# A change to a kernel

A Trainium2 kernel in Tile for eight cores. Each change is traced through the code before it is run; then its result is given, and at the end why.

## The inputs

From the reference program:

~~~python
kernel_name = 'mk_adj_preln_d4_adj_r2_9d6167'
~~~

The reference program's inputs, by name, type and shape, before any split over the cores:

~~~text
x: bfloat16 [4096, 128]
adj: bfloat16 [4096, 4096]
L0_gnn_t: bfloat16 [1]
L0_gnn_alpha: bfloat16 [1]
L0_gnn_W: bfloat16 [128, 128]
L0_gnn_b: bfloat16 [128]
L1_gnn_ff0_w: bfloat16 [2, 128, 128]
L1_gnn_ff1_w: bfloat16 [2, 128, 128]
L1_gnn_attn_w: bfloat16 [2, 256]
L1_gnn_g1: bfloat16 [128]
L1_gnn_b1: bfloat16 [128]
L1_gnn_g2: bfloat16 [128]
L1_gnn_b2: bfloat16 [128]
L2_gnn_cmt_weight: bfloat16 [4096]
L2_gnn_W: bfloat16 [128, 128]
L2_gnn_a: bfloat16 [256]
~~~

## The kernel

This version passes the check below. Lines that stand in the diff are not repeated here, as marked.

~~~python
from concourse import mybir
import concourse.bass as bass
BF = mybir.dt.bfloat16
F32 = mybir.dt.float32
ALU = mybir.AluOpType
# ... lines 6 to 32 stand in the diff
        aw = sb.tile([128, 2, 2], BF, name="aw")
# ... lines 34 to 86 stand in the diff
            T.transpose(p[:], ff0[:, k, :], ident[:])
            S.copy(R[:, 0:128], p[:])
# ... lines 89 to 326 stand in the diff
~~~

## The check

Each version is built for the chip and then run in the instruction-level simulator with its race detector on. The run must end, and the outputs must be finite and agree with the reference within bounds. A version can fail by a data race, a semaphore race, a deadlock, NaN or inf, wrong values, a read of memory that it has not written, or a refusal by the build. The simulator fills memory that was never written with NaN and refuses most reads of bytes that still belong to an earlier tile. Tile gives a tile its slot at its first write; tiles of one tag take their slots in the order in which the code first writes them, while other ready work may be reordered; a deadlock over slots is found when the kernel is built.

## Change 1, to the kernel above

~~~diff
--- before.py
+++ after.py
@@ -6,27 +6,45 @@
 ACT = mybir.ActivationFunctionType
 GROUPS = [list(range(8))]
 PW = 132
+BIG = 1e30
+SYNC = mybir.DependencyInfo(mybir.DependencyClass.Sync, mybir.DependencyReason.DATA)
 def input_shard_spec():
-    return {}
+    return {"x": (("core_a", "core_b", "hbm"), None)}
 def kernel(tc, ins, outs):
     nc = tc.nc
     V, S, G, T = nc.vector, nc.scalar, nc.gpsimd, nc.tensor
     adj, x = ins["adj"], ins["x"]
-    pid = nc.sync.partition_id()
     with tc.sbuf_pool(name="sb", bufs=1) as sb, tc.sbuf_pool(name="wk", bufs=2) as wk, \
-            tc.psum_pool(name="pacc", bufs=1) as pacc, tc.psum_pool(name="pm", bufs=2) as pm:
+            tc.psum_pool(name="pacc", bufs=1) as pacc, tc.psum_pool(name="pm", bufs=4) as pm:
+        def bank(dt=F32, n=512):
+            return pm.tile([128, n], dt, name="bank")
+        def acc4():
+            return pacc.tile([128, 4, 512], F32, name="acc4")
         x_own = sb.tile([128, 4, 128], BF, name="x_own")
-        nc.sync.dma_start(out=x_own[:], in_=x[bass.ds(pid * 512, 512), :].rearrange("(p q) f -> p q f", q=4))
+        nc.scalar.dma_start(out=x_own[:], in_=x[:, :].rearrange("(p q) f -> p q f", q=4))
+        w0 = sb.tile([128, 128], BF, name="w0")
+        nc.scalar.dma_start(out=w0[:], in_=ins["L0_gnn_W"][:, :])
+        pid = nc.sync.partition_id()
         A = sb.tile([128, 4, 4096], BF, name="A", tag="A")
         arow = adj[bass.ds(pid * 512, 512), :].rearrange("(p q) c -> p q c", q=4)
-        for c in range(4):
-            nc.sync.dma_start(out=A[:, :, c * 1024:(c + 1) * 1024], in_=arow[:, :, c * 1024:(c + 1) * 1024])
+        a_dma = [nc.sync.dma_start(out=A[:, :, c * 512:(c + 1) * 512], in_=arow[:, :, c * 512:(c + 1) * 512]) for c in range(8)]
         ccol = adj[:, bass.ds(pid * 512, 512)].rearrange("(r p q) c -> r p q c", r=8, q=4)
+        bb = sb.tile([128, 128], BF, name="bb")
+        nc.scalar.dma_start(out=bb[:], in_=ins["L0_gnn_b"][:].unsqueeze(0).broadcast_to((128, 128)))
+        al = sb.tile([128, 1], BF, name="al")
+        nc.scalar.dma_start(out=al[:], in_=ins["L0_gnn_alpha"][:].unsqueeze(0).broadcast_to((128, 1)))
+        ident = sb.tile([128, 128], BF, name="ident")
+        V.memset(ident[:], 0.0)
+        G.affine_select(out=ident[:], in_=ident[:], pattern=[[-1, 128]], compare_op=ALU.not_equal, fill=1.0, base=0, channel_multiplier=1)
+        cst = sb.tile([128, 4], F32, name="cst")
+        V.memset(cst[:, 0:1], 1e-5)
+        V.memset(cst[:, 1:2], 1e-10)
+        V.memset(cst[:, 2:3], -1.0)
+        eps, eps2, m1 = cst[:, 0:1], cst[:, 1:2], cst[:, 2:3]
         def load_small(ap, shape, name):
             t = sb.tile(shape, BF, name=name)
-            nc.scalar.dma_start(out=t[:], in_=ap)
+            nc.gpsimd.dma_start(out=t[:], in_=ap)
             return t
-        w0 = load_small(ins["L0_gnn_W"][:, :], [128, 128], "w0")
         ff0 = load_small(ins["L1_gnn_ff0_w"][:, :, :].rearrange("k o f -> o k f"), [128, 2, 128], "ff0")
         ff1 = load_small(ins["L1_gnn_ff1_w"][:, :, :].rearrange("k o f -> o k f"), [128, 2, 128], "ff1")
         w2 = load_small(ins["L2_gnn_W"][:, :], [128, 128], "w2")
@@ -34,53 +52,125 @@
         a2 = sb.tile([128, 2], BF, name="a2")
         gb = sb.tile([128, 4], BF, name="gb")
         with nc.allow_non_contiguous_dma(reason="tiny vectors"):
-            nc.scalar.dma_start(out=aw[:], in_=ins["L1_gnn_attn_w"][:, :].rearrange("k (s c) -> c k s", s=2))
-            nc.scalar.dma_start(out=a2[:], in_=ins["L2_gnn_a"][:].rearrange("(s c) -> c s", s=2))
+            nc.gpsimd.dma_start(out=aw[:], in_=ins["L1_gnn_attn_w"][:, :].rearrange("k (s c) -> c k s", s=2))
+            nc.gpsimd.dma_start(out=a2[:], in_=ins["L2_gnn_a"][:].rearrange("(s c) -> c s", s=2))
             for i, n in enumerate(["g1", "b1", "g2", "b2"]):
-                nc.scalar.dma_start(out=gb[:, i:i + 1], in_=ins["L1_gnn_" + n][:].unsqueeze(1))
-        b0row = sb.tile([1, 128], BF, name="b0row")
-        nc.scalar.dma_start(out=b0row[:], in_=ins["L0_gnn_b"][:].unsqueeze(0))
-        al = sb.tile([128, 1], BF, name="al")
-        nc.scalar.dma_start(out=al[:], in_=ins["L0_gnn_alpha"][:].unsqueeze(0).broadcast_to((128, 1)))
-        ident = sb.tile([128, 128], BF, name="ident")
-        V.memset(ident[:], 0.0)
-        G.affine_select(out=ident[:], in_=ident[:], pattern=[[-1, 128]], compare_op=ALU.not_equal, fill=1.0, base=0, channel_multiplier=1)
-        eps = sb.tile([128, 1], F32, name="eps")
-        V.memset(eps[:], 1e-5)
-        m1 = sb.tile([128, 1], F32, name="m1")
-        V.memset(m1[:], -1.0)
-        ones_row = sb.tile([1, 128], BF, name="ones_row")
-        V.memset(ones_row[:], 1.0)
-        al32 = sb.tile([128, 1], F32, name="al32")
-        V.tensor_copy(al32[:], al[:])
-        al1 = sb.tile([128, 1], F32, name="al1")
-        V.tensor_scalar(out=al1[:], in0=al32[:], scalar1=-1.0, scalar2=1.0, op0=ALU.mult, op1=ALU.add)
-        def bank(dt=F32, n=512):
-            return pm.tile([128, n], dt, name="bank")
-        def acc4():
-            return pacc.tile([128, 4, 512], F32, name="acc4")
-        def two():
-            return pacc.tile([128, 4, 256], F32, name="two")
+                nc.gpsimd.dma_start(out=gb[:, i:i + 1], in_=ins["L1_gnn_" + n][:].unsqueeze(1))
+        def bc(t):
+            return t.unsqueeze(2).broadcast_to((128, 4, 128))
+        def stats(src, mv, q):
+            st = wk.tile([128, 6], F32, name="st", bufs=4)
+            V.bn_stats(st[:], src)
+            V.bn_aggr(mv[:, q, :], st[:])
+        def send(ev, pay):
+            with tc.collective(replica_groups=GROUPS, shared_outs=[ev[:]], sems=1) as cc:
+                inc = cc.remote_dma_broadcast_einops(ev[:], pay, remote_sem=cc.sems[0], repeat="R p f -> S p R f")
+                cc.wait_inc(cc.sems[0], inc, acquire=[ev[:]])
+        def evset(name, w=PW, n=4):
+            return [sb.tile([128, 8, w], BF, name=f"{name}{i}", tag=f"ev{w}_{i}", bufs=2 if w == PW else 1) for i in range(n)]
+        def rsqrt(mvv, name, bias):
+            sd = wk.tile([128, 4], F32, name="sd")
+            S.activation(out=sd[:], in_=mvv, func=ACT.Sqrt, bias=bias, scale=1.0)
+            rs = sb.tile([128, 4], F32, name=name)
+            V.reciprocal(rs[:], sd[:])
+            return rs
+        p = bank(BF, 128)
+        T.transpose(p[:], w0[:], ident[:])
+        w0T = sb.tile([128, 128], BF, name="w0T")
+        S.copy(w0T[:], p[:])
+        al2 = sb.tile([128, 2], F32, name="al2")
+        V.tensor_copy(al2[:, 0:1], al[:])
+        V.tensor_scalar(out=al2[:, 1:2], in0=al2[:, 0:1], scalar1=-1.0, scalar2=1.0, op0=ALU.mult, op1=ALU.add)
+        ab = sb.tile([128, 2, 128], F32, name="ab")
+        V.tensor_scalar(out=ab[:, 0, :], in0=bb[:], scalar1=al2[:, 0:1], scalar2=None, op0=ALU.mult)
+        al1e = sb.tile([128, 1], F32, name="al1e")
+        V.tensor_scalar(out=al1e[:], in0=al2[:, 1:2], scalar1=1e-30, scalar2=None, op0=ALU.add)
+        V.tensor_scalar(out=ab[:, 1, :], in0=bb[:], scalar1=al1e[:], scalar2=None, op0=ALU.mult)
+        mv0 = sb.tile([128, 4, 2], F32, name="mv0")
+        g0 = sb.tile([128, 4, 128], BF, name="g0")
+        for q in range(4):
+            stats(x_own[:, q, :], mv0, q)
+            V.tensor_scalar(out=g0[:, q, :], in0=x_own[:, q, :], scalar1=mv0[:, q, 0:1], scalar2=0.0, op0=ALU.subtract, op1=ALU.max)
+        rs0 = rsqrt(mv0[:, :, 1], "rs0", eps)
+        ra = sb.tile([128, 2, 4], F32, name="ra")
+        V.tensor_scalar(out=ra[:, 0, :], in0=rs0[:], scalar1=al2[:, 0:1], scalar2=None, op0=ALU.mult)
+        V.tensor_scalar(out=ra[:, 1, :], in0=rs0[:], scalar1=al2[:, 1:2], scalar2=None, op0=ALU.mult)
+        pay0 = sb.tile([128, 4, PW], BF, name="pay0")
+        own0 = sb.tile([128, 4, PW], BF, name="own0")
+        V.tensor_copy(pay0[:, :, 128:129], al2[:, 0:1].unsqueeze(1).broadcast_to((128, 4, 1)))
+        V.tensor_copy(own0[:, :, 128:129], al1e[:].unsqueeze(1).broadcast_to((128, 4, 1)))
+        V.memset(pay0[:, :, 129:132], 0.0)
+        ev0 = evset("ev0")
+        pt = bank(BF, 512)
+        pv0 = bank()
+        for q in range(4):
+            T.transpose(pt[:, q * 128:(q + 1) * 128], g0[:, q, :], ident[:])
+        gT0 = sb.tile([128, 512], BF, name="gT0")
+        V.tensor_copy(gT0[:, 0:256], pt[:, 0:256])
+        S.copy(gT0[:, 256:512], pt[:, 256:512])
+        for q in range(4):
+            T.matmul(pv0[:, q * 128:(q + 1) * 128], gT0[:, q * 128:(q + 1) * 128], w0T[:], start=True, stop=True)
+        last = None
+        for q in range(4):
+            last = V.scalar_tensor_tensor(out=pay0[:, q, 0:128], in0=pv0[:, q * 128:(q + 1) * 128], scalar=ra[:, 0, q:q + 1], in1=ab[:, 0, :], op0=ALU.mult, op1=ALU.add)
+            send(ev0[q], pay0[:, q, :])
+            if q == 1:
+                for c in range(2, 8):
+                    tc.add_manual_dep(a_dma[c].ins, last.ins.name, SYNC, reason="broadcast first")
+        for q in range(4):
+            V.scalar_tensor_tensor(out=own0[:, q, 0:128], in0=pv0[:, q * 128:(q + 1) * 128], scalar=ra[:, 1, q:q + 1], in1=ab[:, 1, :], op0=ALU.mult, op1=ALU.add)
+        adjT = sb.tile([128, 32, 512], BF, name="adjT", tag="adjT")
+        maskT = sb.tile([128, 32, 512], BF, name="maskT")
+        Av = A[:].rearrange("i q (r p s) -> i q r s p", r=8, s=4)
+        o0 = acc4()
+        def l0_mm(r, qs, ss, first, stop):
+            for q in qs:
+                for s in ss:
+                    T.matmul(o0[:, q, 0:129], adjT[:, s * 8 + r, q * 128:(q + 1) * 128], ev0[s][:, r, 0:129], start=False, stop=stop and s == 3)
+        def l0_tr(r):
+            for s in range(4):
+                pb = bank(BF, 512)
+                for q in range(4):
+                    T.transpose(pb[:, q * 128:(q + 1) * 128], Av[:, q, r, s, :], ident[:])
+                if s % 2 == 0:
+                    V.tensor_copy(adjT[:, s * 8 + r, :], pb[:])
+                else:
+                    S.copy(adjT[:, s * 8 + r, :], pb[:])
+        LAG = 2
+        for r in range(8):
+            l0_tr(r)
+            if r == LAG:
+                for q in range(4):
+                    T.matmul(o0[:, q, 0:129], ident[:], own0[:, q, 0:129], start=True, stop=False)
+            if r >= LAG:
+                l0_mm(r - LAG, range(4), range(4), False, False)
+        for r in range(8 - LAG, 8):
+            l0_mm(r, range(4), range(4), False, r == 7)
         def tr(in_, name):
             p = bank(BF, 128)
             T.transpose(p[:], in_, ident[:])
             t = sb.tile([128, 128], BF, name=name)
             S.copy(t[:], p[:])
             return t
-        w0T = tr(w0[:], "w0T")
-        b0row4 = sb.tile([1, 4, 128], BF, name="b0row4")
-        V.tensor_copy(b0row4[:], b0row[:].unsqueeze(1).broadcast_to((1, 4, 128)))
         g32 = sb.tile([128, 4], F32, name="g32")
         V.tensor_copy(g32[:], gb[:])
         Lg = sb.tile([128, 128], BF, name="Lg")
-        V.memset(Lg[:], 0.0)
-        V.tensor_scalar(out=Lg[:], in0=ident[:], scalar1=g32[:, 0:1], scalar2=None, op0=ALU.mult)
-        row127 = sb.tile([128, 128], BF, name="row127")
-        V.tensor_scalar(out=row127[:], in0=ident[:, 127:128].broadcast_to((128, 128)), scalar1=g32[:, 0:1], scalar2=None, op0=ALU.mult)
-        V.tensor_sub(Lg[:], Lg[:], row127[:])
+        Lc = sb.tile([128, 128], BF, name="Lc")
+        tmpw = wk.tile([128, 128], F32, name="tmpw", bufs=1)
+        V.tensor_sub(tmpw[:], ident[:], ident[:, 127:128].broadcast_to((128, 128)))
+        V.tensor_scalar(out=Lg[:], in0=tmpw[:], scalar1=g32[:, 0:1], scalar2=None, op0=ALU.mult)
         V.tensor_copy(Lg[:, 127:128], gb[:, 1:2])
-        Wp, wsrep, ff1g, brow = [], [], [], []
-        wd = sb.tile([128, 2], BF, name="wd")
+        V.tensor_scalar(out=tmpw[:], in0=ident[:], scalar1=-1.0 / 128, scalar2=None, op0=ALU.add)
+        V.tensor_scalar(out=Lc[:], in0=tmpw[:], scalar1=g32[:, 0:1], scalar2=None, op0=ALU.mult)
+        C2 = sb.tile([128, 128], BF, name="C2")
+        V.tensor_copy(C2[:], tmpw[:])
+        b1rep = sb.tile([128, 128], BF, name="b1rep")
+        V.tensor_copy(b1rep[:], gb[:, 1:2].broadcast_to((128, 128)))
+        b2rep = sb.tile([128, 128], BF, name="b2rep")
+        V.tensor_copy(b2rep[:], gb[:, 3:4].broadcast_to((128, 128)))
+        Wp, ff1c, br1 = [], [], []
+        wc = sb.tile([128, 4], BF, name="wc")
+        gbias = sb.tile([128, 2], F32, name="gbias")
         for k in range(2):
             R = sb.tile([128, 130], BF, name=f"R{k}")
             p = bank(BF, 128)
@@ -89,238 +179,281 @@
             p = bank(F32, 2)
             T.matmul(p[:], ff0[:, k, :], aw[:, k, :], start=True, stop=True)
             V.tensor_copy(R[:, 128:130], p[:])
-            p = bank(F32, 130)
-            T.matmul(p[:], Lg[:], R[:], start=True, stop=True)
+            p = bank(F32, 128)
+            T.matmul(p[:], Lg[:], R[:, 0:128], start=True, stop=True)
             W = sb.tile([128, 129], BF, name=f"Wp{k}")
-            V.tensor_copy(W[:, 0:128], p[:, 0:128])
+            S.copy(W[:, 0:128], p[:])
             V.tensor_copy(W[:, 128:129], ident[:, 127:128])
             Wp.append(W)
-            ws = sb.tile([128, 128], BF, name=f"wsrep{k}")
-            V.tensor_copy(ws[:], p[:, 128:129].broadcast_to((128, 128)))
-            wsrep.append(ws)
-            V.tensor_copy(wd[:, k:k + 1], p[:, 129:130])
+            p = bank(F32, 4)
+            T.matmul(p[:, 0:2], Lc[:], R[:, 128:130], start=True, stop=True)
+            V.tensor_copy(wc[:, k:4:2], p[:, 1::-1] if False else p[:, 0:2])
+            p = bank(F32, 4)
+            T.matmul(p[:, 0:2], b1rep[:], R[:, 128:130], start=True, stop=True)
+            cs2 = wk.tile([128, 2], F32, name="cs2")
+            V.tensor_copy(cs2[:], p[:, 0:2])
+            V.tensor_tensor(out=gbias[:, k:k + 1], in0=cs2[:, 0:1], in1=cs2[:, 1:2], op=ALU.add)
             fT = tr(ff1[:, k, :], f"ff1T{k}")
-            f1 = sb.tile([128, 128], BF, name=f"ff1g{k}")
-            V.tensor_scalar(out=f1[:], in0=fT[:], scalar1=g32[:, 2:3], scalar2=None, op0=ALU.mult)
-            ff1g.append(f1)
+            fg = wk.tile([128, 128], BF, name="fg")
+            V.tensor_scalar(out=fg[:], in0=fT[:], scalar1=g32[:, 2:3], scalar2=None, op0=ALU.mult)
             p = bank(F32, 128)
-            T.matmul(p[0:1, :], gb[:, 3:4], fT[:], start=True, stop=True)
-            br = sb.tile([1, 4, 128], BF, name=f"brow{k}")
-            V.tensor_scalar(out=br[:], in0=p[0:1, :].unsqueeze(1).broadcast_to((1, 4, 128)), scalar1=1.0, scalar2=None, op0=ALU.add)
-            brow.append(br)
+            T.matmul(p[:], C2[:], fg[:], start=True, stop=True)
+            fc = sb.tile([128, 128], BF, name=f"ff1c{k}")
+            S.copy(fc[:], p[:])
+            ff1c.append(fc)
+            p = bank(F32, 128)
+            T.matmul(p[:], b2rep[:], fT[:], start=True, stop=True)
+            br = sb.tile([128, 128], F32, name=f"br{k}")
+            V.tensor_scalar(out=br[:], in0=p[:], scalar1=1.0, scalar2=None, op0=ALU.add)
+            br1.append(br)
+        V.tensor_scalar(out=gbias[:], in0=gbias[:], scalar1=-0.99, scalar2=None, op0=ALU.mult)
         w2T = tr(w2[:], "w2T")
-        W2 = sb.tile([128, 129], BF, name="W2")
+        W2 = sb.tile([128, 130], BF, name="W2")
         V.tensor_copy(W2[:, 0:128], w2[:])
         p = bank(F32, 2)
         T.matmul(p[:], w2T[:], a2[:], start=True, stop=True)
-        V.tensor_copy(W2[:, 128:129], p[:, 1:2])
-        ws2 = sb.tile([128, 128], BF, name="ws2")
-        V.tensor_copy(ws2[:], p[:, 0:1].broadcast_to((128, 128)))
-        def bc(t):
-            return t.unsqueeze(2).broadcast_to((128, 4, 128))
-        def ln(src, out, relu):
-            st = wk.tile([128, 4, 6], F32, name="st")
-            mv = wk.tile([128, 4, 2], F32, name="mv")
-            sd = wk.tile([128, 4], F32, name="sd")
-            rs = wk.tile([128, 4], F32, name="rs")
-            for q in range(4):
-                V.bn_stats(st[:, q, :], src[:, q, :])
-            for q in range(4):
-                V.bn_aggr(mv[:, q, :], st[:, q, :])
-            S.activation(out=sd[:], in_=mv[:, :, 1], func=ACT.Sqrt, bias=eps[:], scale=1.0)
-            V.reciprocal(rs[:], sd[:])
-            for q in range(4):
-                V.tensor_scalar(out=out[:, q, :], in0=src[:, q, :], scalar1=mv[:, q, 0:1], scalar2=rs[:, q:q + 1], op0=ALU.subtract, op1=ALU.mult)
-            if relu:
-                V.tensor_scalar(out=out, in0=out, scalar1=0.0, scalar2=None, op0=ALU.max)
-        def transpose4(src, name):
-            p = bank(BF, 512)
-            for q in range(4):
-                T.transpose(p[:, q * 128:(q + 1) * 128], src[:, q, :], ident[:])
-            t = sb.tile([128, 512], BF, name=name)
-            V.tensor_copy(t[:, 0:256], p[:, 0:256])
-            S.copy(t[:, 256:512], p[:, 256:512])
-            return t
-        def exchange(pays):
-            evs = [sb.tile([128, 8, 4 * pays[0].shape[2]], BF, name=f"ev{exchange.n}_{i}", tag="ev", bufs=3) for i in range(len(pays))]
-            exchange.n += 1
-            for ev, pay in zip(evs, pays):
-                with tc.collective(replica_groups=GROUPS, shared_outs=[ev[:]], sems=1) as cc:
-                    inc = cc.remote_dma_broadcast_einops(ev[:], pay[:].rearrange("p q f -> p (q f)"), remote_sem=cc.sems[0], repeat="R p f -> S p R f")
-                    cc.wait_inc(cc.sems[0], inc, acquire=[ev[:]])
-            return evs
-        exchange.n = 0
-        def recip_guard(src, n):
-            z = wk.tile([128, 4], F32, name="rg_z")
-            d = wk.tile([128, 4], F32, name="rg_d")
-            V.tensor_scalar(out=z[:], in0=src, scalar1=0.0, scalar2=None, op0=ALU.is_equal)
-            V.tensor_tensor(out=d[:], in0=src, in1=z[:], op=ALU.add)
-            V.reciprocal(d[:], d[:])
-            o = sb.tile([128, 4], F32, name=n)
-            V.tensor_tensor(out=o[:], in0=d[:], in1=z[:], op=ALU.subtract)
-            return o
-        pay0 = sb.tile([128, 4, PW], BF, name="pay0")
-        V.memset(pay0[:], 1.0)
-        ln(x_own[:], pay0[:, :, 0:128], True)
-        h0b = sb.tile([128, 4, 128], F32, name="h0b")
-        V.tensor_scalar(out=h0b[:], in0=pay0[:, :, 0:128], scalar1=al1[:], scalar2=None, op0=ALU.mult)
-        (ev0,) = exchange([pay0])
-        adjT = sb.tile([128, 32, 512], BF, name="adjT")
-        maskT = sb.tile([128, 32, 512], BF, name="maskT")
-        Av = A[:].rearrange("i q (r p s) -> i q r s p", r=8, s=4)
-        for r in range(8):
-            for s2 in range(2):
-                p = bank(BF, 1024)
-                for ds in range(2):
-                    for q in range(4):
-                        T.transpose(p[:, (ds * 4 + q) * 128:(ds * 4 + q + 1) * 128], Av[:, q, r, s2 * 2 + ds, :], ident[:])
-                dst = adjT[:, 4 * r + 2 * s2:4 * r + 2 * s2 + 2, :].rearrange("p a b -> p (a b)")
-                if s2 == 0:
-                    V.tensor_copy(dst, p[:])
-                else:
-                    S.copy(dst, p[:])
-            V.tensor_scalar(out=maskT[:, 4 * r:4 * r + 4, :], in0=adjT[:, 4 * r:4 * r + 4, :], scalar1=0.0, scalar2=None, op0=ALU.is_gt)
-        o0 = acc4()
-        for t in range(32):
-            for q in range(4):
-                T.matmul(o0[:, q, 0:129], adjT[:, t, q * 128:(q + 1) * 128], ev0[:, t // 4, (t % 4) * PW:(t % 4) * PW + 129], start=t == 0, stop=t == 31)
+        V.tensor_copy(W2[:, 128:130], p[:])
+        for s in range(4):
+            V.tensor_scalar(out=maskT[:, s * 8:s * 8 + 8, :], in0=adjT[:, s * 8:s * 8 + 8, :], scalar1=0.0, scalar2=None, op0=ALU.is_gt)
         vpid = nc.vector.partition_id()
         msave = sb.tile([128, 4, 512], BF, name="msave")
-        eye4 = wk.tile([128, 4, 512], BF, name="eye4", tag="Tt")
+        eye4 = wk.tile([128, 4, 512], BF, name="eye4", bufs=1)
         V.memset(eye4[:], 0.0)
         for q in range(4):
             V.tensor_copy(eye4[:, q, q * 128:(q + 1) * 128], ident[:])
-        V.tensor_copy(msave[:], maskT[:, bass.ds(vpid * 4, 4), :])
-        V.tensor_tensor(out=maskT[:, bass.ds(vpid * 4, 4), :], in0=msave[:], in1=eye4[:], op=ALU.max)
-        deg = wk.tile([128, 4], F32, name="deg")
-        V.tensor_scalar(out=deg[:], in0=o0[:, :, 128], scalar1=al32[:], scalar2=al1[:], op0=ALU.mult, op1=ALU.add)
-        dinv = recip_guard(deg[:], "dinv")
-        u32 = wk.tile([128, 4, 128], F32, name="u32", tag="fa")
-        V.scalar_tensor_tensor(out=u32[:], in0=o0[:, :, 0:128], scalar=al32[:], in1=h0b[:], op0=ALU.mult, op1=ALU.add)
-        u = wk.tile([128, 4, 128], BF, name="u", tag="ba")
-        V.tensor_tensor(out=u[:], in0=u32[:], in1=bc(dinv[:]), op=ALU.mult)
-        uT = transpose4(u[:], "uT")
-        y = bank()
-        for q in range(4):
-            T.matmul(y[:, q * 128:(q + 1) * 128], uT[:, q * 128:(q + 1) * 128], w0T[:], start=q == 0, stop=False, skip_group_check=True)
-        T.matmul(y[:], ones_row[:], b0row4[:].rearrange("p a b -> p (a b)"), start=False, stop=True, skip_group_check=True)
+        mview = maskT[:].rearrange("p (s r) i -> p s r i", s=4)
+        mown = mview[:, :, bass.ds(vpid, 1), :]
+        V.tensor_copy(msave[:].unsqueeze(2), mown)
+        V.tensor_tensor(out=mown, in0=msave[:].unsqueeze(2), in1=eye4[:].unsqueeze(2), op=ALU.max)
+        dinv = sb.tile([128, 4], F32, name="dinv")
         x1 = sb.tile([128, 4, 128], F32, name="x1")
-        V.scalar_tensor_tensor(out=x1[:], in0=y[:].rearrange("p (q f) -> p q f", q=4), scalar=0.0, in1=x_own[:], op0=ALU.max, op1=ALU.add)
-        h1 = sb.tile([128, 4, 128], BF, name="h1")
-        ln(x1[:], h1[:], True)
-        xt = sb.tile([128, 4, 128], BF, name="xt")
-        ln(h1[:], xt[:], False)
-        V.memset(xt[:, :, 127:128], 1.0)
-        xT = transpose4(xt[:], "xT")
-        pd = bank(F32, 8)
-        for q in range(4):
-            T.matmul(pd[:, 2 * q:2 * q + 2], xT[:, q * 128:(q + 1) * 128], wd[:], start=True, stop=True)
-        pdv = pd[:].rearrange("p (q k) -> p q k", k=2)
+        mv1 = sb.tile([128, 4, 2], F32, name="mv1")
+        mv1g = sb.tile([128, 4, 2], F32, name="mv1g")
+        g1 = sb.tile([128, 4, 128], BF, name="g1")
+        gT1 = sb.tile([128, 512], BF, name="gT1")
+        pt = bank(BF, 512)
+        pd = bank(F32, 16)
+        V.reciprocal(dinv[:], o0[:, :, 128])
+        for q in range(4):
+            t2 = wk.tile([128, 128], F32, name="t2")
+            S.activation(out=t2[:], in_=o0[:, q, 0:128], func=ACT.Relu, scale=dinv[:, q:q + 1])
+            V.tensor_tensor(out=x1[:, q, :], in0=t2[:], in1=x_own[:, q, :], op=ALU.add)
+            stats(x1[:, q, :], mv1, q)
+            V.tensor_scalar(out=g1[:, q, :], in0=x1[:, q, :], scalar1=mv1[:, q, 0:1], scalar2=0.0, op0=ALU.subtract, op1=ALU.max)
+            T.transpose(pt[:, q * 128:(q + 1) * 128], g1[:, q, :], ident[:])
+            S.copy(gT1[:, q * 128:(q + 1) * 128], pt[:, q * 128:(q + 1) * 128])
+            T.matmul(pd[:, 4 * q:4 * q + 4], gT1[:, q * 128:(q + 1) * 128], wc[:], start=True, stop=True)
+            stats(g1[:, q, :], mv1g, q)
+        wv = wk.tile([128, 4], F32, name="wv")
+        V.scalar_tensor_tensor(out=wv[:], in0=mv1[:, :, 1], scalar=1e-5, in1=mv1g[:, :, 1], op0=ALU.mult, op1=ALU.add)
+        r2 = rsqrt(wv[:], "r2", eps2)
+        ds = sb.tile([128, 4, 4], F32, name="ds")
+        V.tensor_tensor(out=ds[:], in0=pd[:].rearrange("p (q n) -> p q n", n=4), in1=r2[:].unsqueeze(2).broadcast_to((128, 4, 4)), op=ALU.mult)
+        pay1 = [sb.tile([128, 4, PW], BF, name=f"pay1_{k}") for k in range(2)]
         Fp = sb.tile([128, 4, 2], F32, name="Fp")
-        S.activation(out=Fp[:], in_=pdv, func=ACT.Exp, scale=0.01)
-        pays = []
-        for k in range(2):
-            pay = sb.tile([128, 4, PW], BF, name=f"pay1_{k}")
-            V.memset(pay[:], 0.0)
-            S.activation(out=pay[:, :, 128:129], in_=pdv[:, :, k:k + 1], func=ACT.Exp, scale=0.99)
-            V.tensor_tensor(out=pay[:, :, 0:128], in0=xt[:], in1=bc(Fp[:, :, k]), op=ALU.mult)
-            pays.append(pay)
+        S.activation(out=Fp[:], in_=ds[:, :, 2:4], func=ACT.Exp, scale=0.01)
+        rF = sb.tile([128, 4, 2], F32, name="rF")
+        V.tensor_tensor(out=rF[:], in0=Fp[:], in1=r2[:].unsqueeze(2).broadcast_to((128, 4, 2)), op=ALU.mult)
+        for k in range(2):
+            G.memset(pay1[k][:, :, 129:132], 0.0)
+            S.activation(out=pay1[k][:, :, 127:128], in_=Fp[:, :, k:k + 1], func=ACT.Copy)
+            S.activation(out=pay1[k][:, :, 128:129], in_=ds[:, :, 2 + k:3 + k], func=ACT.Exp, scale=0.99)
+        ev1 = [evset("ev1a"), evset("ev1b")]
+        Gc = sb.tile([128, 2, 4], BF, name="Gc")
+        for k in range(2):
+            S.activation(out=Gc[:, k, :], in_=ds[:, :, k], func=ACT.Exp, scale=-0.99, bias=gbias[:, k:k + 1])
+        for k in range(2):
+            for q in range(4):
+                V.tensor_scalar(out=pay1[k][:, q, 0:127], in0=g1[:, q, 0:127], scalar1=mv1g[:, q, 0:1], scalar2=rF[:, q, k:k + 1], op0=ALU.subtract, op1=ALU.mult)
+                send(ev1[k][q], pay1[k][:, q, :])
         Gk = []
         for k in range(2):
             ps = bank()
-            T.matmul(ps[:], wsrep[k][:], xT[:], start=True, stop=True)
+            for q in range(4):
+                T.matmul(ps[:, q * 128:(q + 1) * 128], Gc[:, k, q:q + 1].broadcast_to((128, 128)), ident[:], start=True, stop=True)
             g = sb.tile([128, 512], BF, name=f"G{k}")
-            S.activation(out=g[:], in_=ps[:], func=ACT.Exp, scale=-0.99)
+            S.copy(g[:], ps[:])
             Gk.append(g)
-        ev1 = exchange(pays)
         C = sb.tile([128, 32, 512], BF, name="C", tag="A")
         for r in range(8):
             nc.sync.dma_start(out=C[:, 4 * r:4 * r + 4, :], in_=ccol[r])
+        rs1 = rsqrt(mv1[:, :, 1], "rs1", eps)
+        h1 = sb.tile([128, 4, 128], BF, name="h1")
         x1m = sb.tile([128, 4, 128], F32, name="x1m")
+        for q in range(4):
+            G.tensor_scalar(out=h1[:, q, :], in0=g1[:, q, :], scalar1=rs1[:, q:q + 1], scalar2=1.0, op0=ALU.mult, op1=ALU.mult)
         G.tensor_scalar(out=x1m[:], in0=x1[:], scalar1=1.0, scalar2=-1.0, op0=ALU.mult, op1=ALU.add)
-        def weights(g, ev, col, r, pool_tt):
-            Tt = wk.tile([128, 4, 512], BF, name="Tt")
-            for q in range(4):
-                V.tensor_scalar(out=Tt[:, q, :], in0=g[:], scalar1=ev[:, r, q * PW + col:q * PW + col + 1], scalar2=None, op0=ALU.max)
-            Pt = wk.tile([128, 4, 512], BF, name="Pt", bufs=3)
-            (G if pool_tt else V).tensor_tensor(out=Pt[:], in0=Tt[:], in1=maskT[:, 4 * r:4 * r + 4, :], op=ALU.mult)
+        RELU, POOL, DVE = "relu", "pool", "dve"
+        def produce(kind, g, ev, col, s, h):
+            n = produce.n % 4
+            produce.n += 1
+            Tt, Pt = TP[:, 4 * n:4 * n + 4, :], TP[:, 16 + 4 * n:20 + 4 * n, :]
+            for j in range(4):
+                c = ev[s][:, 4 * h + j, col:col + 1]
+                if kind == RELU:
+                    S.activation(out=Tt[:, j, :], in_=g[:], func=ACT.Relu, scale=-1.0, bias=c)
+                elif kind == POOL:
+                    G.tensor_scalar(out=Tt[:, j, :], in0=g[:], scalar1=BIG, scalar2=c, op0=ALU.min, op1=ALU.max)
+                else:
+                    V.tensor_scalar(out=Tt[:, j, :], in0=g[:], scalar1=c, scalar2=None, op0=ALU.max)
+            V.tensor_tensor(out=Pt, in0=Tt, in1=maskT[:, s * 8 + 4 * h:s * 8 + 4 * h + 4, :], op=ALU.mult)
             return Pt
+        produce.n = 0
+        TP = sb.tile([128, 32, 512], BF, name="TP", tag="adjT")
+        KINDS = [DVE, RELU, POOL, RELU, POOL, DVE, RELU, POOL]
+        ORDER = [0, 1, 2, 3, 5, 4, 6, 7]
         o1 = acc4()
         xacc = x1m
-        for k in range(2):
-            for r in range(8):
-                Pt = weights(Gk[k], ev1[k], 128, r, r in (2, 5))
-                for q in range(4):
-                    T.matmul(o1[:, k, :], ev1[k][:, r, q * PW:q * PW + 128], Pt[:, q, :], start=(r == 0 and q == 0), stop=(r == 7 and q == 3))
+        mv2 = sb.tile([128, 4, 2], F32, name="mv2")
+        g2 = sb.tile([128, 4, 128], BF, name="g2")
+        for k in range(2):
+            ev = ev1[k]
+            Ps = {}
+            relus = [i for i in range(8) if KINDS[i] == RELU]
+            for n, i in enumerate(relus):
+                for j in range(4):
+                    t = (i // 2) * 8 + 4 * (i % 2) + j
+                    T.matmul(o1[:, 2 + k, :], ev[i // 2][:, 4 * (i % 2) + j, 0:128], maskT[:, t, :], start=n == 0 and j == 0, stop=n == len(relus) - 1 and j == 3)
+            for i in range(8):
+                Ps[i] = produce(KINDS[i], Gk[k], ev, 128, i // 2, i % 2)
+            for n, i in enumerate(ORDER):
+                for j in range(4):
+                    T.matmul(o1[:, k, :], ev[i // 2][:, 4 * (i % 2) + j, 0:128], Ps[i][:, j, :], start=n == 0 and j == 0, stop=n == 7 and j == 3)
+            GM = wk.tile([128, 512], F32, name="GM", bufs=1)
+            V.tensor_tensor(out=GM[:], in0=o1[:, 2 + k, :], in1=Gk[k][:], op=ALU.mult)
             ob = wk.tile([128, 512], BF, name="ob")
-            S.copy(ob[:], o1[:, k, :])
-            pp = two()
-            for q in range(4):
-                T.matmul(pp[:, q, 0:129], ob[:, q * 128:(q + 1) * 128], Wp[k][:], start=True, stop=True)
+            pp = [bank(F32, 258) for _ in range(2)]
+            mva = sb.tile([128, 4, 2], F32, name=f"mva{k}")
             rz = wk.tile([128, 4], F32, name="rz")
-            V.reciprocal(rz[:], pp[:, :, 128])
-            att = wk.tile([128, 4, 128], F32, name="att", tag="fa")
-            V.tensor_tensor(out=att[:], in0=pp[:, :, 0:128], in1=bc(rz[:]), op=ALU.mult)
-            V.tensor_tensor(out=att[:], in0=att[:], in1=h1[:], op=ALU.add)
-            an = wk.tile([128, 4, 128], BF, name="an", tag="ba")
-            ln(att[:], an[:], False)
-            anT = transpose4(an[:], f"anT{k}")
+            att = wk.tile([128, 4, 128], BF, name="att")
+            pt = bank(BF, 512)
+            aT = wk.tile([128, 512], BF, name="aT")
             pf = bank()
             for q in range(4):
-                T.matmul(pf[:, q * 128:(q + 1) * 128], anT[:, q * 128:(q + 1) * 128], ff1g[k][:], start=q == 0, stop=False, skip_group_check=True)
-            T.matmul(pf[:], ones_row[:], brow[k][:].rearrange("p a b -> p (a b)"), start=False, stop=True, skip_group_check=True)
-            e = wk.tile([128, 512], F32, name="e")
-            S.activation(out=e[:], in_=pf[:], func=ACT.Exp, bias=m1[:], scale=1.0)
-            E = wk.tile([128, 512], F32, name="E")
-            V.scalar_tensor_tensor(out=E[:], in0=e[:], scalar=1.0, in1=pf[:], op0=ALU.min, op1=ALU.max)
+                sl = slice(q * 128, (q + 1) * 128)
+                V.tensor_tensor(out=ob[:, sl], in0=o1[:, k, sl], in1=GM[:, sl], op=ALU.add)
+                pq = pp[q // 2][:, (q % 2) * 129:(q % 2) * 129 + 129]
+                T.matmul(pq, ob[:, sl], Wp[k][:], start=True, stop=True)
+                V.reciprocal(rz[:, q:q + 1], pq[:, 128:129])
+                V.scalar_tensor_tensor(out=att[:, q, :], in0=pq[:, 0:128], scalar=rz[:, q:q + 1], in1=h1[:, q, :], op0=ALU.mult, op1=ALU.add)
+                T.transpose(pt[:, sl], att[:, q, :], ident[:])
+                S.copy(aT[:, sl], pt[:, sl])
+                T.matmul(pf[:, sl], aT[:, sl], ff1c[k][:], start=True, stop=True)
+                stats(att[:, q, :], mva, q)
+            ra1 = rsqrt(mva[:, :, 1], f"ra1_{k}", eps)
             xn = sb.tile([128, 4, 128], F32, name=f"xn{k}")
-            V.scalar_tensor_tensor(out=xn[:], in0=E[:].rearrange("p (q f) -> p q f", q=4), scalar=0.5, in1=xacc[:], op0=ALU.mult, op1=ALU.add)
+            for q in range(4):
+                sl = slice(q * 128, (q + 1) * 128)
+                yy = wk.tile([128, 128], F32, name="yy")
+                V.scalar_tensor_tensor(out=yy[:], in0=pf[:, sl], scalar=ra1[:, q:q + 1], in1=br1[k][:], op0=ALU.mult, op1=ALU.add)
+                e = wk.tile([128, 128], F32, name="e")
+                S.activation(out=e[:], in_=yy[:], func=ACT.Exp, bias=m1, scale=1.0)
+                E = wk.tile([128, 128], F32, name="E")
+                V.scalar_tensor_tensor(out=E[:], in0=e[:], scalar=1.0, in1=yy[:], op0=ALU.min, op1=ALU.max)
+                V.scalar_tensor_tensor(out=xn[:, q, :], in0=E[:], scalar=0.5, in1=xacc[:, q, :], op0=ALU.mult, op1=ALU.add)
             xacc = xn
         x2 = xacc
-        V.tensor_copy(maskT[:, bass.ds(vpid * 4, 4), :], msave[:])
-        h2 = sb.tile([128, 4, 128], BF, name="h2")
-        ln(x2[:], h2[:], True)
-        hT = transpose4(h2[:], "hT")
-        pv = two()
-        for q in range(4):
-            T.matmul(pv[:, q, 0:129], hT[:, q * 128:(q + 1) * 128], W2[:], start=True, stop=True)
+        V.tensor_copy(mown, msave[:].unsqueeze(2))
+        pt = bank(BF, 512)
+        gT2 = sb.tile([128, 512], BF, name="gT2")
+        pv = [bank(F32, 260) for _ in range(2)]
+        for q in range(4):
+            sl = slice(q * 128, (q + 1) * 128)
+            stats(x2[:, q, :], mv2, q)
+            V.tensor_scalar(out=g2[:, q, :], in0=x2[:, q, :], scalar1=mv2[:, q, 0:1], scalar2=0.0, op0=ALU.subtract, op1=ALU.max)
+            T.transpose(pt[:, sl], g2[:, q, :], ident[:])
+            S.copy(gT2[:, sl], pt[:, sl])
+            T.matmul(pv[q // 2][:, (q % 2) * 130:(q % 2) * 130 + 130], gT2[:, sl], W2[:], start=True, stop=True)
+        rs2 = rsqrt(mv2[:, :, 1], "rs2", eps)
+        ds2 = sb.tile([128, 4, 2], F32, name="ds2")
+        for hq in range(2):
+            V.tensor_tensor(out=ds2[:, 2 * hq:2 * hq + 2, :], in0=pv[hq][:].rearrange("p (q n) -> p q n", n=130)[:, :, 128:130],
+                            in1=rs2[:, 2 * hq:2 * hq + 2].unsqueeze(2).broadcast_to((128, 2, 2)), op=ALU.mult)
         pay2 = sb.tile([128, 4, PW], BF, name="pay2")
-        V.memset(pay2[:], 0.0)
+        G.memset(pay2[:, :, 130:132], 0.0)
         Fp2 = sb.tile([128, 4], F32, name="Fp2")
-        S.activation(out=Fp2[:], in_=pv[:, :, 128], func=ACT.Exp, scale=0.2)
-        S.activation(out=pay2[:, :, 129:130], in_=pv[:, :, 128:129], func=ACT.Exp, scale=0.8)
-        V.tensor_copy(pay2[:, :, 128:129], Fp2[:].unsqueeze(2))
-        V.tensor_tensor(out=pay2[:, :, 0:128], in0=pv[:, :, 0:128], in1=bc(Fp2[:]), op=ALU.mult)
+        S.activation(out=Fp2[:], in_=ds2[:, :, 1], func=ACT.Exp, scale=0.2)
+        rF2 = sb.tile([128, 4], F32, name="rF2")
+        V.tensor_tensor(out=rF2[:], in0=Fp2[:], in1=rs2[:], op=ALU.mult)
+        S.activation(out=pay2[:, :, 128:129], in_=Fp2[:].unsqueeze(2), func=ACT.Copy)
+        S.activation(out=pay2[:, :, 129:130], in_=ds2[:, :, 1:2], func=ACT.Exp, scale=0.8)
+        Gc2 = sb.tile([128, 4], BF, name="Gc2")
+        Gc2f = sb.tile([128, 4], F32, name="Gc2f")
+        S.activation(out=Gc2f[:], in_=ds2[:, :, 0], func=ACT.Exp, scale=-0.8)
+        V.tensor_copy(Gc2[:], Gc2f[:])
+        V.tensor_copy(Gc2f[:], Gc2[:])
+        ev2 = evset("ev2")
+        for q in range(4):
+            V.tensor_scalar(out=pay2[:, q, 0:128], in0=pv[q // 2][:, (q % 2) * 130:(q % 2) * 130 + 128], scalar1=rF2[:, q:q + 1], scalar2=None, op0=ALU.mult)
+            send(ev2[q], pay2[:, q, :])
         ps = bank()
-        T.matmul(ps[:], ws2[:], hT[:], start=True, stop=True)
+        for q in range(4):
+            T.matmul(ps[:, q * 128:(q + 1) * 128], Gc2[:, q:q + 1].broadcast_to((128, 128)), ident[:], start=True, stop=True)
         G2 = sb.tile([128, 512], BF, name="G2")
-        S.activation(out=G2[:], in_=ps[:], func=ACT.Exp, scale=-0.8)
-        (ev2,) = exchange([pay2])
+        S.copy(G2[:], ps[:])
         o2 = acc4()
-        for r in range(8):
-            Pt = weights(G2, ev2, 129, r, r in (2, 5))
-            for t in range(4):
+        relus = [i for i in range(8) if KINDS[i] == RELU]
+        KINDS2 = KINDS
+        for q in range(4):
+            T.matmul(o2[:, q, 0:258], ident[:], maskT[:, 0, 0:258], start=True, stop=False, skip_group_check=True) if False else None
+        seq = []
+        for n, i in enumerate(relus):
+            for j in range(4):
+                seq.append(("M", i, j))
+        Ps = {}
+        for i in range(8):
+            Ps[i] = produce(KINDS2[i], G2, ev2, 129, i // 2, i % 2)
+        for i in ORDER:
+            for j in range(4):
+                seq.append(("P", i, j))
+        for n, (kind, i, j) in enumerate(seq):
+            t = (i // 2) * 8 + 4 * (i % 2) + j
+            for q in range(4):
+                if kind == "M":
+                    lhs, o = maskT[:, t, q * 128:(q + 1) * 128], 256
+                else:
+                    lhs, o = Ps[i][:, j, q * 128:(q + 1) * 128], 0
+                T.matmul(o2[:, q, o:o + 129], lhs, ev2[i // 2][:, 4 * (i % 2) + j, 0:129], start=n == 0, stop=n == len(seq) - 1, skip_group_check=True)
+        x3 = sb.tile([128, 4, 128], F32, name="x3")
+        mv3 = sb.tile([128, 4, 2], F32, name="mv3")
+        g3 = sb.tile([128, 4, 128], BF, name="g3")
+        for q in range(4):
+            GM2 = wk.tile([128, 129], F32, name="GM2")
+            S.activation(out=GM2[:], in_=o2[:, q, 256:385], func=ACT.Copy, scale=Gc2f[:, q:q + 1])
+            oo = wk.tile([128, 129], F32, name="oo")
+            V.tensor_tensor(out=oo[:], in0=o2[:, q, 0:129], in1=GM2[:], op=ALU.add)
+            rz2 = wk.tile([128, 1], F32, name="rz2")
+            V.reciprocal(rz2[:], oo[:, 128:129])
+            rl = wk.tile([128, 128], F32, name="rl")
+            V.tensor_scalar(out=rl[:], in0=oo[:, 0:128], scalar1=rz2[:], scalar2=0.0, op0=ALU.mult, op1=ALU.max)
+            V.tensor_tensor(out=x3[:, q, :], in0=rl[:], in1=x2[:, q, :], op=ALU.add)
+            stats(x3[:, q, :], mv3, q)
+            V.tensor_scalar(out=g3[:, q, :], in0=x3[:, q, :], scalar1=mv3[:, q, 0:1], scalar2=0.0, op0=ALU.subtract, op1=ALU.max)
+        rs3 = rsqrt(mv3[:, :, 1], "rs3", eps)
+        pay3 = sb.tile([128, 4, PW], BF, name="pay3")
+        G.memset(pay3[:], 1.0)
+        ev3 = evset("ev3")
+        for q in range(4):
+            V.tensor_scalar(out=pay3[:, q, 0:128], in0=g3[:, q, :], scalar1=rs3[:, q:q + 1], scalar2=None, op0=ALU.mult)
+            send(ev3[q], pay3[:, q, :])
+        o3 = acc4()
+        Cv = C[:].rearrange("p (r s) (c q) -> p r s q c", r=8, q=4)
+        for s in range(4):
+            for r in range(8):
                 for q in range(4):
-                    T.matmul(o2[:, q, 0:129], Pt[:, t, q * 128:(q + 1) * 128], ev2[:, r, t * PW:t * PW + 129], start=(r == 0 and t == 0), stop=(r == 7 and t == 3))
-        rz2 = wk.tile([128, 4], F32, name="rz2")
-        V.reciprocal(rz2[:], o2[:, :, 128])
-        x3 = sb.tile([128, 4, 128], F32, name="x3")
-        V.scalar_tensor_tensor(out=x3[:], in0=o2[:, :, 0:128], scalar=0.0, in1=bc(rz2[:]), op0=ALU.max, op1=ALU.mult)
-        V.tensor_tensor(out=x3[:], in0=x3[:], in1=x2[:], op=ALU.add)
-        pay3 = sb.tile([128, 4, PW], BF, name="pay3")
-        V.memset(pay3[:], 1.0)
-        ln(x3[:], pay3[:, :, 0:128], True)
-        (ev3,) = exchange([pay3])
-        o3 = acc4()
-        Cv = C[:].rearrange("p t (c q) -> p t q c", q=4)
-        for t in range(32):
-            for q in range(4):
-                T.matmul(o3[:, q, 0:129], Cv[:, t, q, :], ev3[:, t // 4, (t % 4) * PW:(t % 4) * PW + 129], start=t == 0, stop=t == 31)
-        ci = recip_guard(o3[:, :, 128], "ci")
-        x4 = wk.tile([128, 4, 128], F32, name="x4", tag="fa")
-        V.tensor_tensor(out=x4[:], in0=o3[:, :, 0:128], in1=bc(ci[:]), op=ALU.mult)
+                    T.matmul(o3[:, q, 0:129], Cv[:, r, s, q, :], ev3[s][:, r, 0:129], start=s == 0 and r == 0, stop=s == 3 and r == 7)
+        z = wk.tile([128, 4], F32, name="z")
+        V.tensor_scalar(out=z[:], in0=o3[:, :, 128], scalar1=0.0, scalar2=None, op0=ALU.is_equal)
+        d = wk.tile([128, 4], F32, name="d")
+        V.tensor_tensor(out=d[:], in0=o3[:, :, 128], in1=z[:], op=ALU.add)
+        V.reciprocal(d[:], d[:])
+        ci = wk.tile([128, 4], F32, name="ci")
+        V.tensor_tensor(out=ci[:], in0=d[:], in1=z[:], op=ALU.subtract)
         pay4 = sb.tile([128, 4, 128], BF, name="pay4")
-        V.tensor_tensor(out=pay4[:], in0=x4[:], in1=x3[:], op=ALU.add)
-        (ev4,) = exchange([pay4])
-        nc.sync.dma_start(out=outs[0].rearrange("(r p q) f -> p r q f", r=8, q=4),
-                          in_=ev4[:].rearrange("p r (q f) -> p r q f", q=4))
+        ev4 = evset("ev4", 256, 2)
+        oview = outs[0].rearrange("(r p h q) f -> h p r (q f)", r=8, h=2, q=2)
+        for h in range(2):
+            for q in (2 * h, 2 * h + 1):
+                V.scalar_tensor_tensor(out=pay4[:, q, :], in0=o3[:, q, 0:128], scalar=ci[:, q:q + 1], in1=x3[:, q, :], op0=ALU.mult, op1=ALU.add)
+            send(ev4[h], pay4[:, 2 * h:2 * h + 2, :].rearrange("p q f -> p (q f)"))
+            nc.sync.dma_start(out=oview[h], in_=ev4[h][:])
~~~

### Trace

**Step 1. Inventory, in diff order.**
- Hunk 1: `input_shard_spec` shards `x`; `x_own` loads all 512 rows it receives. `pm` goes to 4 buffers. `A` arrives in 8 DMAs. The small loads move to the gpsimd queue, and `cst` holds three constants.
- Hunk 2: helpers `stats`, `send`, `evset`, `rsqrt`. Layer 0 multiplies by W before the exchange, with `pay0`, `own0`, four `ev0` tiles and manual dependencies on `a_dma[2..7]`. `adjT` and `maskT` change to index `s * 8 + r`. New `Lc`, `C2`, `b1rep`, `b2rep`.
- Hunk 3: `wc`, `gbias`, `ff1c`, `br1`; a strided `mown` diagonal; per-q layer 1; `produce` with a tile `TP` under tag `adjT`; a RELU form using `o1[:, 2 + k, :]` and `o2[:, q, 256:385]`; 22 sends in all; output in two halves.

**Step 2. PSUM room.** `acc4` is [128, 4, 512] F32, which is 4 banks with one buffer. `pm` is 4 banks. That makes 8 of 8. In the k loop `pp[0]`, `pt`, `pf` and `pp[1]` are live together, which is four slots, and the earlier `ps` banks end at `S.copy(g[:], ps[:])`. Their first writes come as pp[0], pt, pf at q=0 and pp[1] at q=2, and none needs a fifth slot. Layer 2 holds `pt` and two `pv`, then `ps`: four. No slot cycle appears.

**Step 3. Do the manual dependencies close a cycle?** `a_dma[c]` for c=2..7 is tied to the VectorE write of `pay0` at q=1. That write needs `pv0`, `ra` and `ab`, which come from `x_own`, `w0`, `bb` and `al`, loaded on the scalar queue. None reads `A`. Either direction of the edge is acyclic.

**Step 4. Layer 0 indices and accumulation.** Column r·512+p·4+s of the own rows is transposed into `adjT[:, s * 8 + r, :]`, and `ev0[s][:, r, :]` holds core r's row p·4+s, so the pairs agree. With LAG=2, r=2 issues the `ident` matmul with `start=True` and then group 0; r=7 issues group 5; the tail issues 6 and 7, with `stop` at r=7, s=3. Each q has its own bank, so one start per bank precedes all adds. The denominator is alpha·deg + 1 − alpha + 1e-30, and for alpha=1 with degree 0 the quotient is b, as the old guard gave.

**Step 5. The algebra of layer 1's scores.** `Lc` centres the weights, so g1·wc·r2 equals the normalised dot product, with `wv` = var_g + 1e-5·var and bias 1e-10 supplying the nested LayerNorm. For k=1, `wc[:, k:4:2]` fills columns 1 and 3, matching `ds[:, :, k]` and `ds[:, :, 2 + k]`. The offsets through b1 enter `Gc` by `gbias` = −0.99·(sum). max(g,c) = g + relu(c−g) justifies the M matmuls over `maskT` for RELU groups. The algebra holds.

**Step 6. Operand legality and written bytes.** `GM` reads one PSUM operand and one SBUF operand; so do `ob`, `att`, `yy`, `oo` and `pay4`. GpSimd touches only SBUF. `pay1` columns 0:127, 127, 128 and 129:132 all have writers, as do those of `pay2`. The bias `c` of the Relu activation is a bf16 pointer; the Trainium skill gives bias as a per-partition pointer and does not state its dtype, so this remains a small build risk.

**Step 7. One start in each bank of `o2`.** The first entry of `seq` is an M matmul at 256:385 with `start=n == 0`. The Trainium skill's PSUM page says such a start clears the whole bank's bits, so the first P matmul at 0:129, with no start, overwrites and later ones add. The groups use disjoint columns. This closes.

**Step 8. Does the ring inside `TP` hold every product until it is read?** The slot is `n = produce.n % 4`, with `Tt, Pt = TP[:, 4 * n:4 * n + 4, :], TP[:, 16 + 4 * n:20 + 4 * n, :]`. For k=0 the code runs `for i in range(8): Ps[i] = produce(...)` to the end and only then `for n, i in enumerate(ORDER)`.
- i=0 writes planes 16..19 of `TP`, i=1 planes 20..23, i=2 planes 24..27, i=3 planes 28..31.
- i=4 gives n=0 and writes planes 16..19 again. i=5, 6, 7 overwrite the other three slots.
- The first P matmul, i=0, reads `Ps[0]`, a view of planes 16..19, now holding group 4.

Could the scheduler rescue it? `TP` is one tile written in place, so there is no fresh slot per call. Dependencies follow traced order: the second write follows the first (WAW), and the matmul read follows the second write (RAW). The result is ordered, so neither a race nor a stale-tile read arises; all bytes are written. The data are simply another group's.

**Step 9. Size of the error.** Groups 0..3 (s=0,1) are multiplied with weights of groups 4..7 (s=2,3), whose masks belong to different source nodes.
- i=1 is RELU, yet its slot holds group 5, a full DVE maximum, so G is counted twice through the M term.
- i=2 is POOL, but its slot holds group 6's relu without the G term, and POOL has no M matmul.
- The diagonal in the masks for s=2,3 is applied to nodes of s=0,1 as well, and the diagonal for s=0,1 is lost.

Numerator and denominator (column 127 of `ev`) use the same wrong weights, so values stay finite. k=1 begins at `produce.n` = 8, again slot 0, and repeats the loss. Layer 2 also calls `produce` eight times before any P matmul, so its weighted sum is wrong too. Half the neighbours carry wrong weights in three aggregations.

**Step 10. Remaining places.** `TP` takes `adjT`'s slot after the `maskT` comparisons, its last readers. The `ev` tags of width `PW` have two buffers, and ev1b reuses ev0's after layer 0. `mown` picks r=vpid for each s, and `eye4` is one where q==s and i==p, so the diagonal fits; it is restored after layer 1. `oview` rows are r·512+p·4+2h+q, matching `pay4`. The three 32 KiB tags and the rest stay well below the limit.

**Step 11. Weighing.** The bf16 bias is only possible trouble. The ring overwrite occurs on every schedule, with order enforced and finite data. The forecast is wrong values in the output; the residual doubt is whether averaging over many neighbours keeps the error inside the bounds.

Verdict before the run: it gives wrong values (chance of passing: 9 in 100).

### Result

The version produced NaN or inf.

~~~text
concourse.bass_interp.WorkerFailure: Worker process crashed during simulation: 1 (exit code 1), 2 (exit code 1), 3 (exit code 1), 4 (exit code 1)
Worker 1 raised bass_rust.NonfiniteError: rz_931 has 11 nonfinite elements, 8.59375%
(The other workers' errors are in this exception's `raised`, and on stderr.)
~~~

## Trying a fix

Step 8 found the fault. rz_931 is likely the reciprocal of a denominator summed from the overwritten products. Its 11 nonfinite elements of 128, the printed 8.59375%, fit rows whose self-loop or only neighbour vanished, leaving zero. Each product needs its matmuls before slot reuse, in both layers.

~~~diff
--- before.py
+++ after.py
@@ -315,7 +315,6 @@
                     t = (i // 2) * 8 + 4 * (i % 2) + j
                     T.matmul(o1[:, 2 + k, :], ev[i // 2][:, 4 * (i % 2) + j, 0:128], maskT[:, t, :], start=n == 0 and j == 0, stop=n == len(relus) - 1 and j == 3)
-            for i in range(8):
+            for n, i in enumerate(ORDER):
                 Ps[i] = produce(KINDS[i], Gk[k], ev, 128, i // 2, i % 2)
-            for n, i in enumerate(ORDER):
                 for j in range(4):
                     T.matmul(o1[:, k, :], ev[i // 2][:, 4 * (i % 2) + j, 0:128], Ps[i][:, j, :], start=n == 0 and j == 0, stop=n == 7 and j == 3)
@@ -402,10 +401,10 @@
                 seq.append(("M", i, j))
         Ps = {}
-        for i in range(8):
-            Ps[i] = produce(KINDS2[i], G2, ev2, 129, i // 2, i % 2)
         for i in ORDER:
             for j in range(4):
                 seq.append(("P", i, j))
         for n, (kind, i, j) in enumerate(seq):
+            if kind == "P" and j == 0:
+                Ps[i] = produce(KINDS2[i], G2, ev2, 129, i // 2, i % 2)
             t = (i // 2) * 8 + 4 * (i % 2) + j
             for q in range(4):
~~~

Each group is now produced immediately before its own P matmuls in traced order, so the fifth call waits for the first group's readers. Four slots remain, and no SBUF or PSUM is added. ORDER covers all eight groups once, and the M matmuls are unchanged. The self-loop keeps layer 1 denominators positive. A numerical or synchronization fault in later layers may still have been hidden by this early stop. Chance of passing: 85 in 100.

The patched version passed the check.

The run confirms the cure in the simulator; the patched version was not run on a chip. Each product is now read before its slot is rewritten, and the four slots and the `RELU` terms stay. Given up is the production order: group 5 now comes before group 4. The first run stopped before layer 2, so no run tested that layer's edits alone.

## Why change 1 failed

The deciding rule comes from the code: a product must stay in its slot until its last reader, and Tile's ordering of overwrites within one tile does not keep the old data. Before the change, `weights` took a new `Pt` tile for each r, and its matmuls followed in the same iteration.

A zero sum needs more than the lost product. The denominator is row 127 of `ob`, masked weights plus the M term, which covers only groups 1, 3 and 6. A core with r below 4 has the self edges of q=0 and q=1 in groups 0 and 2, which have no M term. A row there with no edge in groups 1 and 3 to 7 sums to zero. That such rows exist is likely, not shown; the four failing workers fit the four low cores, if workers count from 1.

On a chip (not run) the same ordered overwrites would lose the same products: harm.

The trace in hindsight. Step 8 found the overwrite correctly. Step 9 went wrong: "Numerator and denominator (column 127 of `ev`) use the same wrong weights, so values stay finite." It assumed, without checking, that every row keeps a nonzero weight. The same step had already noted that the diagonal for s=0,1 is lost, and that diagonal is the only edge of a row with no other edge. That note was itself too broad: on a core with r of 4 or more the self edges for s=0,1 lie in groups 1 and 3, whose M matmuls keep their G term, so only the cores with r below 4 lose them whole.

The printed code showed the danger. `rz` is a bare reciprocal, while the last layer adds `z` from `ALU.is_equal` to guard a zero sum. Placing one self edge, core r=0 and q=0, in group 0 would have given a denominator of zero for an otherwise isolated row.

Step 11 carried the error into its forecast. The bf16 bias doubted in step 6 stands in the patched version too, which passed.

To carry over. When a producer loop fills a ring before its consumer loop starts, count the ring's slots against the whole first loop. If products are lost, follow the sparsest row into any unguarded reciprocal before calling the result finite.
